# A change to a kernel

A Trainium2 kernel in raw Bass. Each change is traced through the code before it is run; then its result is given, and at the end why.

## The inputs

From the reference program:

~~~python
kernel_name = 'mk_gnn_resnorm_d4_gnn_r8_10e350'
~~~

The reference program's inputs, by name, type and shape:

~~~text
x: float32 [12500, 32]
src: int32 [200000]
dst: int32 [200000]
edge_attr_32: float32 [200000, 32]
edge_attr_4: float32 [200000, 4]
L0_gnn_beta1: float32 [1]
L0_gnn_beta2: float32 [1]
L0_gnn_beta3: float32 [1]
L1_gnn_W1: float32 [32, 64]
L1_gnn_b1: float32 [64]
L1_gnn_W2: float32 [64, 256]
L1_gnn_b2: float32 [256]
L1_gnn_si_w0: float32 [8, 8]
L1_gnn_si_w1: float32 [8, 8]
L2_gnn_lambda_max: float32 [1]
L2_gnn_cheb_W: float32 [96, 32]
L2_gnn_cheb_b: float32 [32]
L2_gnn_src_W: float32 [32, 32]
L2_gnn_src_b: float32 [32]
L2_gnn_dst_W: float32 [32, 32]
L2_gnn_dst_b: float32 [32]
L2_gnn_attn: float32 [1, 32]
L3_gnn_W_l_in: float32 [64, 32]
L3_gnn_b_l_in: float32 [64]
L3_gnn_W_r_in: float32 [64, 32]
L3_gnn_W_l_out: float32 [32, 64]
L3_gnn_b_l_out: float32 [32]
L3_gnn_W_r_out: float32 [32, 64]
~~~

## The kernel

This version passes the check below. Parts that the changes do not touch are left out, as marked.

~~~python
import concourse.bass as bass
from concourse import mybir
from contextlib import ExitStack, contextmanager
from itertools import count
F32 = mybir.dt.float32
BF16 = mybir.dt.bfloat16
I32 = mybir.dt.int32
ALU = mybir.AluOpType
ACT = mybir.ActivationFunctionType
AX = mybir.AxisListType
P = 128
N = 12500
E = 200000
D = 32
NT = (N + P - 1) // P
NP = NT * P
EP, EC = 125, E // 125
U = 16
# ... lines 19 to 22 left out
AW = 36
# ... lines 24 to 52 left out
def over(ap, n, shape):
    return ap.unsqueeze(n).broadcast_to(shape)
def build(nc, A, out):
    ctx = ExitStack()
    with ctx:
        def sb(name, shape, dt=F32):
            return ctx.enter_context(sbuf(nc, name, shape, dt))
        def dram(name, shape, dt):
            return nc.dram_tensor(name, shape, dt, kind="Internal").ap()
        table = dram("table", (NP, W), F32)
        order = dram("order", (NP, 4), I32)
        srcw = dram("srcw", (E + U, 1), I32)
        attw = dram("attw", (E + U, AW), F32)
        recs = dram("recs", (MAXU, P, RW), I32)
        ident = sb("ident", [P, P])
        tri = sb("tri", [P, P])
        onesq = sb("onesq", [P, P])
        iota16 = sb("iota16", [P, U])
        nid = sb("nid", [P, NT], I32)
        degf = sb("degf", [P, NT])
        startf = sb("startf", [P, NT])
        kmax = sb("kmax", [P, NT])
        place = sb("place", [P, NT], I32)
        tcol = sb("tcol", [P, NT], I32)
        ulim = sb("ulim", [P, NT + 1], I32)
        ulimf = sb("ulimf", [P, NT + 1])
        ucnt = sb("ucnt", [P, 2], I32)
        x = sb("x", [P, NT, D])
        row = sb("row", [P, NT, W])
        agg = sb("agg", [P, NT, D + 1])
        aux = sb("aux", [P, NT, D])
        mx = sb("mx", [P, NT])
        small = sb("small", [P, 6, NT])
        g = sb("g", [P, B, U, W])
        rec = sb("rec", [P, B, RW], I32)
        rs = sb("rs", [P, 2, G7, W])
        big = sb("big", [P, NT * 96])
        negbeta = sb("negbeta", [P, 3])
        selfw = sb("selfw", [D, D])
        w1 = sb("w1", [P, 2, P])
        w2 = sb("w2", [P, 4, 64])
# ... lines 94 to 100 stand in the diff
        cb = sb("cb", [P, D])
        fw = sb("fw", [D, 2 * D])
        fb = sb("fb", [P, 2 * D])
        att = sb("att", [P, D])
        win_ = sb("w_in", [2 * D, MH])
        bin_ = sb("b_in", [P, MH])
        wout = sb("w_out", [MH, 2 * D])
        bout = sb("b_out", [P, D])
        WEIGHT_LOADS = 1 + 24 + 4 + 2 * 5 + 4 + 8 + 6
        tally = ctx.enter_context(nc.semaphore("tally"))
        s_attr = ctx.enter_context(nc.semaphore("attributes_copied"))
        def make_constants():
            with phase(nc, "iota_done", "const_loaded") as (iota_done, const_loaded), \
                    sbuf(nc, "io", [P, P], I32) as io, sbuf(nc, "pc", [P, 1], I32) as pc, \
                    sbuf(nc, "iof", [P, P], F32) as iof, sbuf(nc, "pcf", [P, 1], F32) as pcf, \
                    sbuf(nc, "zero", [P, AW * U], F32) as zero, nc.Block() as block:
                @block.gpsimd
                def _(pool):
                    nc.gpsimd.iota(io[:], [[1, P]], base=0, channel_multiplier=0)
                    nc.gpsimd.iota(pc[:], [[0, 1]], base=0, channel_multiplier=1)
                    nc.gpsimd.iota(place[:], [[1, NT]], base=0, channel_multiplier=NT)
                    nc.gpsimd.iota(tcol[:], [[1, NT]], base=0, channel_multiplier=0)
                    pool.drain().then_inc(iota_done, 1)
                @block.vector
                def _(dve):
                    nc.vector.memset(onesq[:], 1.0)
                    nc.vector.memset(g[:], 0.0)
                    nc.vector.memset(row[:], 0.0)
                    nc.vector.memset(zero[:], 0.0)
                    nc.vector.memset(selfw[:], 0.0)
                    nc.vector.memset(w1[:], 0.0)
                    nc.vector.memset(ones3[:], 1.0)
                    dve.drain()
                    nc.vector.memset(row[:, :, ONE:ONE + 1], 1.0).then_inc(iota_done, 1)
                    dve.wait_ge(iota_done, 2)
# ... lines 136 to 150 left out
        def edges_by_target(unsorted, first, dst_i, hi, lo, iob):
            names = ("cut", "counted", "turned", "looked_up", "placed", "rows_loaded", "rows_left", "src_stored", "attr_stored", "copied")
            with ExitStack() as st:
                s2 = lambda n, sh, dt=F32: st.enter_context(sbuf(nc, n, sh, dt))
                ps = lambda n, sh, dt=F32: st.enter_context(psum(nc, n, sh, dt))
# ... lines 156 to 169 left out
                rows = s2("rows", [EP, AW])
# ... lines 171 to 176 left out
                with phase(nc, *names) as sem, nc.Block() as block:
                    cut, counted, turned, looked_up, placed, rows_loaded, rows_left, src_stored, attr_stored, copied = sem
                    @block.sync
                    def _(sp):
                        sp.dma_start(src_all[:], A["src"].rearrange("(p c) -> p c", c=EC)).then_inc(copied, 16)
                        sp.wait_ge(copied, 16)
                        with sp.If(flag(sp) > 0):
                            with sp.Fori(0, EC) as j:
                                sp.wait_ge(rows_left, j + 1)
                                sp.dma_start(rows[:], by_col[bass.ds(j, 1), :, :].rearrange("c p f -> p (c f)")).then_inc(rows_loaded, 16)
# ... lines 187 to 195 left out
                    def _(dve):
                        dve.wait_ge(copied, 16)
                        with dve.If(flag(dve) > 0):
# ... lines 199 to 204 left out
                            with dve.Fori(0, EC) as j:
# ... lines 206 to 221 left out
                                nc.vector.tensor_reduce(place[:, 0:1], same[:], axis=AX.X, op=ALU.add)
# ... lines 223 to 225 left out
                                nc.vector.tensor_reduce(place[:, 1:2], sel[:], axis=AX.X, op=ALU.add)
# ... lines 227 to 237 left out
                            with pe.Fori(0, EC) as j:
                                pe.wait_ge(cut, j + 1)
                                nc.tensor.matmul(targets[:], onesq[0:EP, 0:EP], diag[:], start=True, stop=True)
                                nc.tensor.matmul(added[:], oh_hi[:], oh_lo[:], start=True, stop=True)
                                nc.tensor.transpose(ohtp[:, 0:EP], oh_hi[:], identb[0:EP, 0:EP]).then_inc(counted, 1)
                                pe.wait_ge(turned, j + 1)
                                nc.tensor.matmul(found[:], hi_t[:], free[:], start=True, stop=True).then_inc(looked_up, 1)
                        with pe.Else():
                            pe.drain()
                    @block.gpsimd
                    def _(pool):
                        with pool.If(flag(pool) > 0):
                            pool.sem_inc(rows_left, 1)
                            with pool.Fori(0, EC) as j:
                                pool.wait_ge(placed, j + 1)
                                pool.wait_ge(rows_loaded, 16 * (j + 1))
                                pool.sem_inc(tally, 1)
                                nc.gpsimd.indirect_dma_start(out=srcw, out_offset=bass.IndirectOffsetOnAxis(ap=place_i[:, 0:1], axis=0),
                                                             in_=src_col[:], in_offset=None).then_inc(src_stored, 16)
                                nc.gpsimd.indirect_dma_start(out=attw, out_offset=bass.IndirectOffsetOnAxis(ap=place_i[:, 0:1], axis=0),
                                                             in_=rows[:], in_offset=None).then_inc(attr_stored, 16)
                                pool.wait_ge(src_stored, 16 * (j + 1))
                                pool.wait_ge(attr_stored, 16 * (j + 1))
                                pool.sem_inc(rows_left, 1)
                        with pool.Else():
                            pool.drain()
        def load_weights(act, weights_loaded):
            act.dma_start(selfw[0:8, 0:8], A["si_w0"]).then_inc(weights_loaded, 16)
            for m in range(3):
                for i in range(8):
                    act.dma_start(selfw[8 + 3 * i + m:9 + 3 * i + m, 8 + 8 * m:16 + 8 * m], A["si_w1"][i:i + 1, :]).then_inc(weights_loaded, 16)
            for c in range(4):
                act.dma_start(w1[D * c:D * (c + 1), c % 2, MH * (c // 2):MH * (c // 2 + 1)], A["W1"]).then_inc(weights_loaded, 16)
            w2_in = A["W2"].rearrange("h (k c) -> h k c", k=4)
            b2_in = A["b2"].rearrange("(z k c) -> z k c", z=1, k=4)
# ... lines 273 to 281 stand in the diff
                           (fb[:, 0:D], spread(A["src_b"], D)), (fb[:, D:2 * D], spread(A["dst_b"], D)),
                           (att[:], A["attn"].broadcast_to([P, D])), (small[:, 5, 4:5], spread(A["lambda_max"], 1)),
                           (win_[0:D, :], A["W_l_in_T"]), (win_[D:2 * D, :], A["W_r_in_T"]), (bin_[:], spread(A["b_l_in"], MH)),
# ... lines 285 to 292 stand in the diff
                nc.vector.tensor_copy(b2b[:, k], left)
                dve.drain()
                nc.vector.tensor_tensor(left, left, b2b[:, k], ALU.subtract)
                nc.vector.tensor_scalar(b2t[:, k], b2b[:, k], ident[0:3, k:k + 1], None, ALU.mult)
# ... lines 297 to 303 stand in the diff
            with pe_ctx:
                s = lambda n, sh, dt=F32: pe_ctx.enter_context(sbuf(nc, n, sh, dt))
                ps = lambda n, sh: pe_ctx.enter_context(psum(nc, n, sh, F32))
                dst_i = s("dst_i", [EP, EC], I32)
                next_i = s("next_i", [EP, EC], I32)
                part_i = s("part_i", [EP, EC], I32)
                falls = s("falls", [EP, 1])
                unsorted = s("unsorted", [P, 1], I32)
                hi = s("hi", [EP, EC], BF16)
                lo = s("lo", [EP, EC], BF16)
                iob = s("iob", [P, P], BF16)
                ioi = s("ioi", [P, P], I32)
                iobs = big[0:EP, 0:P * CH // 2].bitcast(BF16).rearrange("p (n c) -> p n c", c=CH)
                ohh = s("ohh", [EP, 2, NT, CH], BF16)
                ohl = s("ohl", [EP, 2, P, CH], BF16)
                zb = s("zb", [EP, P], BF16)
                hist = ps("hist", [NT, P])
                with phase(nc, "dst_loaded", "onehot", "used", "hist_zero", "iota_ready", "weights_loaded") as \
                        (dst_loaded, onehot, used, hist_zero, iota_ready, weights_loaded), nc.Block() as block:
                    @block.scalar
                    def _(act):
                        load_weights(act, weights_loaded)
                    @block.sync
                    def _(sp):
                        sp.dma_start(dst_i[:], A["dst"].rearrange("(p c) -> p c", c=EC)).then_inc(dst_loaded, 16)
                        sp.dma_start(next_i[0:EP - 1, :], A["dst"][1:1 + (EP - 1) * EC].rearrange("(p c) -> p c", c=EC)).then_inc(dst_loaded, 16)
                        sp.dma_start(next_i[EP - 1:EP, 0:EC - 1], A["dst"][E - EC + 1:E].rearrange("(p c) -> p c", p=1)).then_inc(dst_loaded, 16)
                        sp.dma_start(next_i[EP - 1:EP, EC - 1:EC], A["dst"][E - 1:E].rearrange("(p c) -> p c", p=1)).then_inc(dst_loaded, 16)
                    @block.gpsimd
                    def _(pool):
                        nc.gpsimd.iota(ioi[:], [[1, P]], base=0, channel_multiplier=0).then_inc(iota_ready, 1)
                    @block.vector
                    def _(dve):
                        nc.vector.memset(zb[:], 0.0).then_inc(hist_zero, 1)
                        dve.wait_ge(iota_ready, 1)
                        nc.vector.tensor_copy(iob[:], ioi[:])
                        nc.vector.tensor_copy(iobs, over(ioi[0:EP, :], 2, [EP, P, CH]))
# ... lines 341 to 343 left out
                        nc.vector.tensor_reduce(falls[:], part_i[:], axis=AX.X, op=ALU.add)
# ... lines 345 to 353 left out
                        with dve.Fori(0, EC // (2 * CH)) as it:
                            for h in range(2):
# ... lines 356 to 358 left out
                                nc.vector.tensor_tensor(ohh[:, h], iobs[:, 0:NT],
                                                        over(hi[:, bass.ds(c0, CH)], 1, [EP, NT, CH]), ALU.is_equal)
                                nc.vector.tensor_tensor(ohl[:, h], iobs,
                                                        over(lo[:, bass.ds(c0, CH)], 1, [EP, P, CH]), ALU.is_equal)
# ... lines 363 to 366 left out
                    def _(pe):
# ... lines 368 to 370 left out
                        with pe.Fori(0, EC // (2 * CH)) as it:
                            for h in range(2):
                                pe.wait_ge(onehot, 2 * it + h + 1)
                                pe.sem_inc(tally, 1)
                                for c in range(CH):
                                    last = nc.tensor.matmul(hist[:], ohh[:, h, :, c], ohl[:, h, :, c], start=False, stop=False)
                                last.then_inc(used, 1)
                        nc.tensor.matmul(hist[:], zb[:, 0:NT], zb[:], start=False, stop=True)
                with ExitStack() as st:
                    s2 = lambda n, sh, dt=F32: st.enter_context(sbuf(nc, n, sh, dt))
# ... lines 381 to 397 left out
                    with phase(nc, "counted", "summed", "node_iota") as (counted, summed, node_iota), nc.Block() as block:
# ... lines 399 to 404 left out
                        def _(dve):
# ... lines 406 to 410 left out
                            nc.vector.tensor_reduce(cnt[:, SPLIT:SPLIT + 1], deg[:], axis=AX.X, op=ALU.add)
# ... lines 412 to 415 left out
                            nc.vector.tensor_tensor(oh, over(iocl[:], 2, [NT, SPLIT, P]), over(cls[:], 1, [NT, SPLIT, P]), ALU.is_equal)
                            dve.drain()
                            nc.vector.tensor_reduce(cnt[:, 0:SPLIT], oh, axis=AX.X, op=ALU.add)
# ... lines 419 to 438 left out
                            nc.vector.tensor_tensor(cum[:], cum[:], over(base[:], 2, [NT, SPLIT, P]), ALU.add)
# ... lines 440 to 442 left out
                            nc.vector.tensor_reduce(pos[:], cum[:].rearrange("p b l -> p l b"), axis=AX.X, op=ALU.add)
# ... lines 444 to 458 left out
                    with phase(nc, "staged0", "staged1", "free0", "free1", "stored0", "stored1") as sem, nc.Block() as block:
# ... lines 460 to 470 left out
                        def _(pool):
                            for h in range(2):
                                pool.sem_inc(free[h], 1)
                            with pool.Fori(0, P // (2 * C8)) as it:
                                for h in range(2):
                                    pool.wait_ge(staged[h], 2 * it + 2)
                                    pool.sem_inc(tally, 1)
                                    for c in range(C8):
                                        nc.gpsimd.indirect_dma_start(
                                            out=order, out_offset=bass.IndirectOffsetOnAxis(ap=ix[:, h, c:c + 1], axis=0),
# ... lines 481 to 485 left out
        def load_order():
            with ExitStack() as st:
                s2 = lambda n, sh, dt=F32: st.enter_context(sbuf(nc, n, sh, dt))
# ... lines 489 to 497 left out
                with phase(nc, "order_loaded", "deg_ready", "transposed", "diag_ready", "spread") as \
# ... lines 499 to 503 left out
                    def _(dve):
# ... lines 505 to 513 left out
                        nc.vector.tensor_reduce(kcol[:], tps[:], axis=AX.X, op=ALU.max)
# ... lines 515 to 547 left out
        def write_records():
            with sbuf(nc, "ixs", [P, G7], I32) as ixs, sbuf(nc, "xs", [P, G7, D], F32) as xs, \
# ... lines 550 to 558 left out
                def _(dve):
# ... lines 560 to 563 left out
                    with dve.Fori(0, record_groups(dve)) as it:
                        ts = []
                        for b in range(BR):
                            last = dve.value_load(ulim[0:1, bass.ds(dve.snap(tile, min_val=0, max_val=NT - 1) + 1, 1)], min_val=0, max_val=1 << 20)
                            with dve.If(last == it * BR + b):
# ... lines 569 to 574 left out
                        for b, t in enumerate(ts):
# ... lines 576 to 582 left out
                        for b, t in enumerate(ts):
# ... lines 584 to 595 left out
                def _(pool):
                    with pool.Fori(0, record_groups(pool)) as it:
                        for b in range(BR):
                            pool.wait_ge(base_ready, BR * it + b + 1)
                            pool.sem_inc(tally, 1)
                            nc.gpsimd.indirect_dma_start(out=win[:, b], out_offset=None, in_=srcw,
                                                         in_offset=bass.IndirectOffsetOnAxis(ap=bi[:, b:b + 1], axis=0)).then_inc(window[b], 16)
                        with pool.If(it < NG):
                            pool.wait_ge(nodes_named, it + 1)
                            pool.sem_inc(tally, 1)
                            for c in range(G7):
                                nc.gpsimd.indirect_dma_start(out=xs[:, c], out_offset=None, in_=A["x"],
                                                             in_offset=bass.IndirectOffsetOnAxis(ap=ixs[:, c:c + 1], axis=0),
# ... lines 609 to 631 left out
        def scatter_rows(dest, width, bound=None, beside=None):
            more = {} if bound is None else {"bounds_check": bound, "oob_is_err": False}
            with phase(nc, "staged0", "staged1", "stored0", "stored1") as sem, nc.Block() as block:
# ... lines 635 to 645 left out
                def _(pool):
                    with pool.Fori(0, NG // 2) as it:
                        for h in range(2):
                            pool.wait_ge(staged[h], 16 * (it + 1))
                            pool.sem_inc(tally, 1)
                            for c in range(G7):
                                nc.gpsimd.indirect_dma_start(
                                    out=dest, out_offset=bass.IndirectOffsetOnAxis(ap=rs[:, h, c, ID:ID + 1].bitcast(I32), axis=0),
# ... lines 654 to 674 left out
        def gather_unit(pool, it, h, full, got):
# ... lines 676 to 678 left out
            for c in range(U):
                with pool.If(nk > c):
                    nc.gpsimd.indirect_dma_start(out=g[:, h, c], out_offset=None, in_=table,
                                                 in_offset=bass.IndirectOffsetOnAxis(ap=rec[:, h, c:c + 1], axis=0)).then_inc(got, 16)
# ... lines 683 to 691 left out
        def sum_rows(dve, values, keep, t, h, valid, wp, red, cols):
            nc.vector.tensor_tensor(wp[:, h, :, 0:cols], values[:, :, 0:cols], over(keep, 2, [P, U, cols]), ALU.mult)
            dve.drain()
            nc.vector.tensor_reduce(red[:, h, 0:cols], wp[:, h, :, 0:cols].rearrange("p c f -> p f c"), axis=AX.X, op=ALU.add)
# ... lines 696 to 699 left out
        def gather_sum(then, after_root=None):
            with sbuf(nc, "valid", [P, B, U], F32) as valid, sbuf(nc, "wp", [P, B, U, D + 1], F32) as wp, \
                    sbuf(nc, "red", [P, B, D + 1], F32) as red, \
# ... lines 703 to 719 left out
                def _(dve):
                    nc.vector.memset(agg[:], 0.0)
                    dve.drain()
                    total = [dve.alloc_register(unique(nc, f"rows{h}")) for h in range(B)]
# ... lines 724 to 726 left out
                    with dve.Fori(0, groups(dve)) as it:
                        for h in range(B):
# ... lines 729 to 731 left out
                            sum_rows(dve, g[:, h], valid[:, h], t, h, valid, wp, red, D)
                            own = agg[:, bass.ds(t, 1), 0:D].rearrange("p a f -> p (a f)")
                            nc.vector.tensor_tensor(own, own, red[:, h, 0:D], ALU.add)
# ... lines 735 to 742 left out
        def gather_attend(logits, then, after_root, place_sources=False):
            with sbuf(nc, "valid", [P, B, U], F32) as valid, sbuf(nc, "wp", [P, B, U, D + 1], F32) as wp, \
                    sbuf(nc, "red", [P, B, D + 1], F32) as red, sbuf(nc, "lg", [P, B, U], F32) as lg, \
                    sbuf(nc, "pr", [P, B, U], F32) as pr, sbuf(nc, "st", [P, B, 4], F32) as st, \
# ... lines 747 to 780 left out
                def _(act):
                    with act.Fori(0, groups(act)) as it:
                        for h in range(B):
                            act.wait_ge(logits_ready, B * it + h + 1)
                            act.sem_inc(tally, 1)
                            nc.scalar.activation(pr[:, h], lg[:, h], ACT.Exp, bias=st[:, h, 1:2], scale=-1.0)
# ... lines 787 to 790 left out
                def _(dve):
                    total = [dve.alloc_register(unique(nc, f"rows{h}")) for h in range(B)]
# ... lines 793 to 795 left out
                    with dve.Fori(0, groups(dve)) as it:
                        for h in range(B):
# ... lines 798 to 802 left out
                            logits(dve, h, over(mine, 1, [P, U, D]), wp[:, h], lg[:, h], valid[:, h])
                            dve.drain()
                            m_t = mx[:, bass.ds(t, 1)]
                            nc.vector.tensor_reduce(st[:, h, 3:4], lg[:, h], axis=AX.X, op=ALU.min)
# ... lines 807 to 813 left out
                            sum_rows(dve, g[:, h], pr[:, h], t, h, valid, wp, red, D + 1)
                            own = agg[:, bass.ds(t, 1), :].rearrange("p a f -> p (a f)")
                            nc.vector.scalar_tensor_tensor(own, own, st[:, h, 2:3], red[:, h, :], ALU.mult, ALU.add)
# ... lines 817 to 827 left out
        def node_product(source, kin, weight, m, finish, store=None):
            with sbuf(nc, "stage", [P, 2, G7, kin], F32) as stage, sbuf(nc, "xt", [kin, 2, G7 * P], F32) as xt, \
# ... lines 830 to 866 left out
                def _(pe):
                    def turn(i, h):
                        pe.wait_ge(staged, i + 1)
                        pe.sem_inc(tally, 1)
                        for c in range(G7):
                            last = nc.tensor.transpose(tp[:, h, c * P:(c + 1) * P], stage[:, h, c], ident[:])
                        last.then_inc(transposed, 1)
                    def multiply(i, h):
# ... lines 875 to 878 left out
                        for c in range(G7):
                            last = nc.tensor.matmul(po[:, h, c * m:(c + 1) * m], xt[:, h, c * P:(c + 1) * P], weight, start=True, stop=True)
                        last.then_inc(product, 1)
# ... lines 882 to 913 left out
        own = row[:, :, 0:D]
        def moments(dve):
            nc.vector.tensor_reduce(small[:, 2], scratch, axis=AX.X, op=ALU.add)
# ... lines 917 to 919 left out
            nc.vector.tensor_tensor(x[:], scratch, over(small[:, 2], 2, [P, NT, D]), ALU.subtract)
# ... lines 921 to 923 left out
            nc.vector.tensor_reduce(small[:, 3], scratch, axis=AX.X, op=ALU.add)
            dve.drain()
            nc.vector.tensor_scalar(small[:, 0], small[:, 3], 1.0 / D, EPS_LN, ALU.mult, ALU.add)
        def divide(dve):
            nc.vector.reciprocal(small[:, 2], small[:, 1])
            dve.drain()
            nc.vector.tensor_tensor(x[:], x[:], over(small[:, 2], 2, [P, NT, D]), ALU.mult)
            dve.drain()
        def divide_to_row(dve):
            divide(dve)
            nc.vector.tensor_copy(own, x[:])
# ... lines 935 to 949 left out
        def square(dve):
            nc.vector.tensor_tensor(scratch, own, own, ALU.mult)
            dve.drain()
            nc.vector.tensor_reduce(small[:, 0], scratch, axis=AX.X, op=ALU.add)
            dve.drain()
            nc.vector.tensor_scalar(small[:, 0], small[:, 0], EPS_NORM ** 2 / 100, None, ALU.max)
        def first_square(dve):
            nc.vector.tensor_copy(own, x[:])
            dve.drain()
            square(dve)
        def divide_and_square(dve):
            nc.vector.reciprocal(small[:, 2], agg[:, :, D])
            dve.drain()
            nc.vector.tensor_tensor(own, agg[:, :, 0:D], over(small[:, 2], 2, [P, NT, D]), ALU.mult)
# ... lines 964 to 972 left out
        def start_with_self(r):
            def start(dve):
                nc.vector.tensor_copy(beta, negbeta[:, bass.ds(r, 1)])
                nc.vector.tensor_tensor(aux[:], own, over(small[:, 3], 2, [P, NT, D]), ALU.mult)
# ... lines 977 to 980 left out
                nc.vector.tensor_reduce(mx[:], scratch, axis=AX.X, op=ALU.add)
# ... lines 982 to 984 left out
        def cosine(dve, h, mine, wp, lg, valid):
            nc.vector.tensor_tensor(wp[:, :, 0:D], g[:, h, :, 0:D], mine, ALU.mult)
            dve.drain()
            nc.vector.tensor_reduce(lg, wp[:, :, 0:D], axis=AX.X, op=ALU.add)
# ... lines 989 to 996 left out
        def attended_sum(dve):
            nc.vector.tensor_tensor(scratch, x[:], own, ALU.add)
# ... lines 999 to 1002 left out
        node_product(x, D, selfw[:], D, lambda dve, tiles, prod: nc.vector.tensor_copy(lin[:, tiles, :], prod), store="ready")
# ... lines 1004 to 1013 left out
        def divide_and_scale(dve):
            divide(dve)
            nc.vector.tensor_tensor(own, x[:], over(dinv, 2, [P, NT, D]), ALU.mult)
        edge_messages(nc, locals(), messages_in, divide_and_scale)
        cat = big[:].rearrange("p (t f) -> p t f", f=3 * D)
        with ExitStack() as st:
            hc = st.enter_context(sbuf(nc, "hc", [P, NT, D], F32))
            store_table(beside=lambda dve: nc.vector.tensor_copy(cat[:, :, 0:D], x[:]))
            def first_term(dve):
                c1 = cat[:, :, D:2 * D]
                nc.vector.tensor_tensor(c1, agg[:, :, 0:D], over(dinv, 2, [P, NT, D]), ALU.mult)
# ... lines 1025 to 1028 left out
                nc.vector.tensor_tensor(own, c1, over(dinv, 2, [P, NT, D]), ALU.mult)
            gather_sum(first_term)
            store_table()
            def second_term(dve):
                c2 = cat[:, :, 2 * D:3 * D]
                nc.vector.tensor_tensor(c2, agg[:, :, 0:D], over(dinv, 2, [P, NT, D]), ALU.mult)
# ... lines 1035 to 1042 left out
            def relu_bias(dve, tiles, prod):
                nc.vector.tensor_tensor(hc[:, tiles, :], prod, over(cb[:], 1, [P, G7, D]), ALU.add)
# ... lines 1045 to 1047 left out
            def both(dve, tiles, prod):
                nc.vector.tensor_tensor(row[:, tiles, 0:D], prod[:, :, 0:D], over(fb[:, 0:D], 1, [P, G7, D]), ALU.add)
                nc.vector.tensor_tensor(aux[:, tiles, :], prod[:, :, D:2 * D], over(fb[:, D:2 * D], 1, [P, G7, D]), ALU.add)
            node_product(hc, D, fw[:], 2 * D, both, store="made")
            def additive(dve, h, mine, wp, lg, valid):
# ... lines 1053 to 1057 left out
                nc.vector.tensor_tensor(e, e, over(att[:], 1, [P, U, D]), ALU.mult)
                dve.drain()
                nc.vector.tensor_reduce(lg, e, axis=AX.X, op=ALU.add)
                dve.drain()
                masked(dve, lg, valid, -1.0)
            def attended(dve):
                nc.vector.tensor_scalar(small[:, 2], agg[:, :, D], 0.0, None, ALU.is_equal)
                dve.drain()
                nc.vector.tensor_tensor(small[:, 2], small[:, 2], agg[:, :, D], ALU.add)
                dve.drain()
                nc.vector.reciprocal(small[:, 3], small[:, 2])
                dve.drain()
                nc.vector.tensor_tensor(scratch, agg[:, :, 0:D], over(small[:, 3], 2, [P, NT, D]), ALU.mult)
                dve.drain()
                nc.vector.tensor_tensor(scratch, scratch, x[:], ALU.add)
                dve.drain()
                moments(dve)
            gather_attend(additive, attended, divide_to_row)
        ax = big[:, 0:NT * 2 * D].rearrange("p (t f) -> p t f", f=2 * D)
        with ExitStack() as st:
            hid = st.enter_context(sbuf(nc, "hid", [P, NT, MH], F32))
            store_table(beside=lambda dve: nc.vector.tensor_copy(ax[:, :, D:2 * D], x[:]))
            gather_sum(lambda dve: nc.vector.tensor_copy(ax[:, :, 0:D], agg[:, :, 0:D]))
            def relu_in(dve, tiles, prod):
                nc.vector.tensor_tensor(hid[:, tiles, :], prod, over(bin_[:], 1, [P, G7, MH]), ALU.add)
                dve.drain()
                nc.vector.tensor_scalar(hid[:, tiles, :], hid[:, tiles, :], 0.0, None, ALU.max)
            node_product(ax, 2 * D, win_[:], MH, relu_in)
            def outs(dve, tiles, prod):
                nc.vector.tensor_copy(row[:, tiles, 0:D], prod[:, :, 0:D])
                nc.vector.tensor_tensor(aux[:, tiles, :], prod[:, :, D:2 * D], over(bout[:], 1, [P, G7, D]), ALU.add)
            node_product(hid, MH, wout[:], 2 * D, outs, store="made")
            def last_sum(dve):
                nc.vector.tensor_tensor(scratch, agg[:, :, 0:D], aux[:], ALU.add)
                dve.drain()
                nc.vector.tensor_tensor(scratch, scratch, x[:], ALU.add)
                dve.drain()
                moments(dve)
            gather_sum(last_sum, divide_to_row)
        scatter_rows(out, D, bound=N - 1)
def edge_messages(nc, v, then, after_root):
    tally, g, rec, agg, iota16, attw, ident = (v[k] for k in ("tally", "g", "rec", "agg", "iota16", "attw", "ident"))
    s_attr, root = v["s_attr"], v["root"]
# ... lines 1101 to 1124 stand in the diff
        names = v["NAMES"] + [f"attr{b}" for b in range(B)] + \
            ["packed", "turned", "turned_copied", "hidden", "hidden_relu", "weights", "weights_used", "squares", "roots"]
        with phase(nc, *names) as sem, nc.Block() as block:
            full, used, got, attr = (sem[B * k:B * (k + 1)] for k in range(4))
            packed, turned, turned_copied, hidden, hidden_relu, weights, weights_used, squares, roots = sem[4 * B:]
            @block.sync
            def _(sp):
                with sp.Fori(0, groups(sp)) as it:
                    for h in range(B):
                        load_record(sp, it, h, full[h], used[h])
            @block.gpsimd
            def _(pool):
                pool.wait_ge(s_attr, 16)
                with pool.Fori(0, groups(pool)) as it:
                    for h in range(B):
                        pool.wait_ge(full[h], 16 * (it + 1))
                        pool.sem_inc(tally, 1)
                        nc.gpsimd.indirect_dma_start(out=ea[:, h].rearrange("p a b -> p (a b)"), out_offset=None, in_=attw,
                                                     in_offset=bass.IndirectOffsetOnAxis(ap=rec[:, h, R_BASE:R_BASE + 1], axis=0)).then_inc(attr[h], 16)
                        gather_unit(pool, it, h, full[h], got[h])
            @block.tensor
            def _(pe):
                def turn(nk, h, s, n):
                    with pe.If(nk > 4 * s):
                        pe.wait_ge(turned_copied, n + 1)
                        pe.sem_inc(tally, 1)
                        nc.tensor.transpose(etp[:, s % 2, 0:P], ep[:, h % 2, 4 * s * D:4 * (s + 1) * D], ident[:]).then_inc(turned, 1)
                    with pe.Else():
                        pe.drain().then_inc(turned, 1)
                def hide(nk, s, n):
                    with pe.If(nk > 4 * s):
                        pe.wait_ge(turned_copied, n + 3)
                        pe.wait_ge(hidden_relu, n + 1)
                        for c in range(2):
                            last = nc.tensor.matmul(hps[:, s % 2, c * P:(c + 1) * P], w1[:, c], et[:, s % 2], start=True, stop=True)
                        last.then_inc(hidden, 1)
                    with pe.Else():
                        pe.drain().then_inc(hidden, 1)
                def weigh(nk, s, n):
# ... lines 1164 to 1175 stand in the diff
                pe.sem_inc(turned, 5)
                pe.sem_inc(hidden, 2)
                pe.sem_inc(weights, 4)
                with pe.Fori(0, groups(pe)) as it:
                    for h in range(B):
                        pe.wait_ge(packed, B * it + h + 1)
                        pe.sem_inc(tally, 1)
                        nk = pe.value_load(rec[0:1, h, R_NK:R_NK + 1], min_val=0, max_val=U)
                        n = S * (B * it + h)
                        turn(nk, h, 0, n)
                        for s in range(1, S):
                            turn(nk, h, s, n + s)
                            hide(nk, s - 1, n + s - 1)
                        hide(nk, S - 1, n + S - 1)
                        for s in range(S):
                            weigh(nk, s, n + s)
            @block.scalar
            def _(act):
                def copy(nk, s, n):
                    act.wait_ge(turned, n + 6)
                    act.wait_ge(hidden, n + 1)
                    act.sem_inc(tally, 1)
                    with act.If(nk > 4 * s):
                        nc.scalar.copy(et[:, s % 2], etp[:, s % 2, 0:P]).then_inc(turned_copied, 1)
                    with act.Else():
                        act.drain().then_inc(turned_copied, 1)
                def relu(nk, s, n):
                    act.wait_ge(hidden, n + 3)
                    act.wait_ge(weights, n + 1)
                    act.sem_inc(tally, 1)
                    with act.If(nk > 4 * s):
                        nc.scalar.activation(ht[:, s].rearrange("p c n -> p (c n)"), hps[:, s % 2, 0:2 * P], ACT.Relu, bias=b1[:, 0:1]).then_inc(hidden_relu, 1)
                    with act.Else():
                        act.drain().then_inc(hidden_relu, 1)
                act.sem_inc(turned_copied, 2)
                act.sem_inc(hidden_relu, 2)
                with act.Fori(0, groups(act)) as it:
                    for h in range(B):
                        act.wait_ge(full[h], 16 * (it + 1))
                        act.sem_inc(tally, 1)
                        nk = act.value_load(rec[0:1, h, R_NK:R_NK + 1], min_val=0, max_val=U)
                        n = S * (B * it + h)
                        act.wait_ge(attr[h], 16 * (it + 1))
                        act.wait_ge(turned, n + 1)
                        nc.scalar.activation(ep[:, h % 2].rearrange("p (c f) -> p c f", f=D), ea[:, h, :, 0:D], ACT.Copy).then_inc(packed, 1)
                        copy(nk, 0, n)
                        for s in range(1, S):
                            copy(nk, s, n + s)
                            relu(nk, s - 1, n + s - 1)
                        relu(nk, S - 1, n + S - 1)
                root(act, squares, roots)
            @block.vector
            def _(dve):
                nc.vector.memset(agg[:], 0.0)
                nc.vector.memset(t1[:], 0.0)
                nc.vector.memset(part[:], 0.0)
                dve.drain()
                total = [dve.alloc_register(unique(nc, f"rows{h}")) for h in range(B)]
                for h in range(B):
                    dve.reg_mov(total[h], 0)
                    dve.sem_inc(used[h], 1)
                dve.sem_inc(weights_used, 2)
                def numbers(h, it):
                    dve.wait_ge(full[h], 16 * (it + 1))
                    dve.sem_inc(tally, 1)
                    return (dve.value_load(rec[0:1, h, R_TILE:R_TILE + 1], min_val=0, max_val=NT - 1),
                            dve.value_load(rec[0:1, h, R_NK:R_NK + 1], min_val=0, max_val=U))
                with dve.Fori(0, groups(dve)) as it:
                    following = numbers(0, it)
                    for h in range(B):
                        t, nk = following
                        dve.reg_add(total[h], total[h], nk)
# ... lines 1248 to 1264 stand in the diff
                            dve.wait_ge(weights, n + 5)
# ... lines 1266 to 1283 stand in the diff
                        if h + 1 < B:
                            following = numbers(h + 1, it)
                        dve.drain()
# ... lines 1287 to 1299 stand in the diff
                then(dve)
                dve.drain().then_inc(squares, 1)
                dve.wait_ge(roots, 1)
                after_root(dve)
_PLAIN = {
    "x": "x", "src": "src", "dst": "dst", "W1": "L1_gnn_W1", "b1": "L1_gnn_b1", "W2": "L1_gnn_W2", "b2": "L1_gnn_b2",
    "si_w0": "L1_gnn_si_w0", "si_w1": "L1_gnn_si_w1", "lambda_max": "L2_gnn_lambda_max", "cheb_W": "L2_gnn_cheb_W",
    "cheb_b": "L2_gnn_cheb_b", "src_W": "L2_gnn_src_W", "src_b": "L2_gnn_src_b", "dst_W": "L2_gnn_dst_W",
    "dst_b": "L2_gnn_dst_b", "attn": "L2_gnn_attn", "b_l_in": "L3_gnn_b_l_in", "b_l_out": "L3_gnn_b_l_out",
}
_TURNED = {"W_l_in_T": "L3_gnn_W_l_in", "W_r_in_T": "L3_gnn_W_r_in", "W_l_out_T": "L3_gnn_W_l_out", "W_r_out_T": "L3_gnn_W_r_out"}
def kernel(**inputs):
    import numpy as np
    import concourse.bacc as bacc
    from concourse.bass_utils import run_bass_kernel_spmd
    arrays = {name: np.ascontiguousarray(inputs[of]) for name, of in _PLAIN.items()}
    arrays |= {name: np.ascontiguousarray(np.asarray(inputs[of]).T) for name, of in _TURNED.items()}
    arrays["betas"] = np.concatenate([np.asarray(inputs[f"L0_gnn_beta{i}"]) for i in (1, 2, 3)])
    arrays["attr"] = np.concatenate([np.asarray(inputs["edge_attr_32"]), np.asarray(inputs["edge_attr_4"])], axis=1)
    nc = bacc.Bacc("TRN2", target_bir_lowering=False, num_devices=1)
    aps = {n: nc.dram_tensor(f"in_{n}", a.shape, mybir.dt.from_np(a.dtype), kind="ExternalInput").ap() for n, a in arrays.items()}
    out = nc.dram_tensor("out_x", (N, D), F32, kind="ExternalOutput").ap()
    build(nc, aps, out)
    r = run_bass_kernel_spmd(nc, [{f"in_{n}": a for n, a in arrays.items()}], core_ids=[0])
    return r.results[0]["out_x"]
~~~

## The check

Each version is built for the chip and then run in the instruction-level simulator with its race detector on. The run must end, and the outputs must be finite and agree with the reference within bounds. A version can fail by a data race, a semaphore race, a deadlock, NaN or inf, wrong values, a read of memory that it has not written, or a refusal by the build. The simulator fills memory that was never written with NaN and refuses most reads of bytes that still belong to an earlier tile. The race detector takes semaphore waits and drains, with what follows from them, as order. Queue order serves between TensorE's matmuls and transposes, except in the row-tile case below; on another engine it does not order a compute instruction's write after an earlier compute instruction's read, whatever the distance. It also counts as data races, when nothing orders them, two engines on one PSUM bank and 32-partition quadrant, reads included; two matmuls from different row tiles of one tiling mode into one bank and quadrant; and two Pool instructions in which different Q7 cores both read or both write the same 16 partitions, the cores being counted from each operand's start partition. A wait on an engine's compute instruction covers its earlier compute instructions. Most reads of SBUF or PSUM bytes last written under another tensor's name are refused, padding included.

## Change 1, to the kernel above

~~~diff
--- before.py
+++ after.py
@@ -94,7 +94,7 @@
         b1 = sb("b1", [P, 1])
         b2 = sb("b2", [3, 4, 64])
         b2b = sb("b2b", [3, 3, 4 * 64], BF16)
-        b2s = sb("b2s", [3, 2, 4 * 64], BF16)
+        b2s = sb("b2s", [3, 4, 4, 64], BF16)
         b2t = sb("b2t", [3, 3, 4 * 64])
         ones3 = sb("ones3", [3, P], BF16)
         cw = sb("cw", [3 * D, D])
@@ -273,9 +273,9 @@
             for half in range(2):
                 rows = slice(MH * half, MH * (half + 1))
                 act.dma_start(b1[rows], A["b1"].rearrange("(a b) -> a b", b=1)).then_inc(weights_loaded, 16)
-                for k, of in enumerate((0, 3, 1, 2)):
+                for k, of in enumerate((1, 0, 3, 2)):
                     act.dma_start(w2[rows, k], w2_in[:, of]).then_inc(weights_loaded, 16)
-            for k, of in enumerate((0, 3, 1, 2)):
+            for k, of in enumerate((1, 0, 3, 2)):
                 act.dma_start(b2[:, k], b2_in[:, of].broadcast_to([3, 64])).then_inc(weights_loaded, 16)
             spread = lambda a, n: a.rearrange("(a b) -> a b", a=1).broadcast_to([P, n])
             for to, of in ((cw[:], A["cheb_W"]), (cb[:], spread(A["cheb_b"], D)), (fw[:, 0:D], A["src_W"]), (fw[:, D:2 * D], A["dst_W"]),
@@ -285,8 +285,8 @@
                            (wout[:, 0:D], A["W_l_out_T"]), (wout[:, D:2 * D], A["W_r_out_T"]), (bout[:], spread(A["b_l_out"], D))):
                 act.dma_start(to, of).then_inc(weights_loaded, 16)
         def prepare_weights(dve):
-            nc.vector.tensor_scalar(w2[:, 1], w2[:, 1], 1.0 / 3 ** 0.5, None, ALU.mult)
-            nc.vector.tensor_scalar(b2[:, 1], b2[:, 1], 1.0 / 3 ** 0.5, None, ALU.mult)
+            nc.vector.tensor_scalar(w2[:, 2], w2[:, 2], 1.0 / 3 ** 0.5, None, ALU.mult)
+            nc.vector.tensor_scalar(b2[:, 2], b2[:, 2], 1.0 / 3 ** 0.5, None, ALU.mult)
             dve.drain()
             left = b2[:].rearrange("p k c -> p (k c)")
             for k in range(3):
@@ -297,7 +297,7 @@
                 dve.drain()
             nc.vector.tensor_reduce(left, b2t[:].rearrange("p k c -> p c k"), axis=AX.X, op=ALU.add)
             dve.drain()
-            nc.vector.tensor_copy(b2s[:], over(left, 1, [3, 2, 4 * 64]))
+            nc.vector.tensor_copy(b2s[:], over(b2[:], 2, [3, 4, 4, 64]))
         def count_and_order():
             CH = 16
             pe_ctx = ExitStack()
@@ -1101,24 +1101,21 @@
     w1, w2, b1, b2s, ones3 = (v[k] for k in ("w1", "w2", "b1", "b2s", "ones3"))
     groups, load_record, gather_unit, wait_rows = (v[k] for k in ("groups", "load_record", "gather_unit", "wait_rows"))
     S = U // 4
-    w2f = w2[:].rearrange("h k c -> h (k c)")
     with ExitStack() as st:
         s2 = lambda n, sh, dt=F32: st.enter_context(sbuf(nc, n, sh, dt))
         ea = s2("ea", [P, B, U, AW])
         valid = s2("valid", [P, U])
         sh = s2("sh", [P, U, 4])
-        zz = s2("zz", [P, U, 24])
-        v0 = s2("v0", [P, 3, U, 8])
+        zz = s2("zz", [P, 6, U, 8])
         vm = s2("vm", [P, U, 8, 3])
         ep = s2("ep", [P, 2, U * D])
         et = s2("et", [P, 2, P])
         ht = s2("ht", [P, 4, 2, P])
-        p1 = s2("p1", [P, 2, 4, 24, 8])
-        p2 = s2("p2", [P, 2, 3, 32, 8])
+        prod = s2("prod", [P, 2, 6, 4 * 8, 8])
         t1 = s2("t1", [P, U, 8])
         tm = s2("tm", [P, 3, U, 8])
-        part = s2("part", [P, S + 1, D])
-        red = s2("red", [P, D])
+        part = s2("part", [P, S + 1, 5 * 8])
+        red = s2("red", [P, 5 * 8])
         etp = st.enter_context(psum(nc, "etp", [P, 2, 512], F32))
         hps = st.enter_context(psum(nc, "hps", [P, 2, 512], F32))
         wps = st.enter_context(psum(nc, "wps", [P, 2, 4, 256], F32))
@@ -1164,12 +1161,13 @@
                     with pe.If(nk > 4 * s):
                         pe.wait_ge(hidden_relu, n + 3)
                         pe.wait_ge(weights_used, n + 1)
-                        for half in range(2):
-                            nc.tensor.matmul(wps[:, s % 2, 2 * half:2 * half + 2].rearrange("p c k -> p (c k)"), ones3[:],
-                                             b2s[:].rearrange("b c k -> b (c k)"), start=True, stop=False)
-                        for c in (0, 2, 1, 3):
+                        for k in (0, 2):
+                            nc.tensor.matmul(wps[:, s % 2, k:k + 2].rearrange("p k c -> p (k c)"), ones3[:],
+                                             b2s[:, k:k + 2].rearrange("b k c i -> b (k c i)"), start=True, stop=False)
+                        for c, k in ((0, 0), (2, 2), (1, 0), (3, 2), (2, 0), (0, 2), (3, 0), (1, 2)):
                             rows = slice(MH * (c // 2), MH * (c // 2 + 1))
-                            last = nc.tensor.matmul(wps[:, s % 2, c], ht[rows, s, c % 2], w2f[rows], start=False, stop=c % 2 == 1)
+                            last = nc.tensor.matmul(wps[:, s % 2, k:k + 2, c * 64:(c + 1) * 64], ht[rows, s, c % 2], w2[rows, k:k + 2],
+                                                    start=False, stop=(c, k) in ((3, 0), (1, 2)))
                         last.then_inc(weights, 1)
                     with pe.Else():
                         pe.drain().then_inc(weights, 1)
@@ -1248,17 +1246,17 @@
                         dve.wait_ge(attr[h], 16 * (it + 1))
                         dve.wait_ge(got[h], dve.snap(total[h]) * 16)
                         nc.vector.tensor_scalar(valid[:], iota16[:], rec[:, h, R_NV:R_NV + 1].bitcast(F32), None, ALU.is_lt)
-                        nc.vector.tensor_copy(zz[:, :, 16:24], g[:, h, :, 0:8])
+                        nc.vector.tensor_copy(zz[:, 0], g[:, h, :, 0:8])
                         dve.drain()
                         nc.vector.tensor_tensor(sh[:], ea[:, h, :, D:D + 4], over(valid[:], 2, [P, U, 4]), ALU.mult)
                         dve.drain()
                         vec = g[:, h, :, 8:D].rearrange("p c (i m) -> p c i m", m=3)
                         nc.vector.tensor_tensor(vm[:], vec, over(sh[:, :, 1:4], 2, [P, U, 8, 3]), ALU.mult)
-                        nc.vector.tensor_tensor(v0[:].rearrange("p m c i -> p c i m"), vec,
+                        nc.vector.tensor_tensor(zz[:, 3:6].rearrange("p m c i -> p c i m"), vec,
                                                 sh[:, :, 0:1].unsqueeze(3).broadcast_to([P, U, 8, 3]), ALU.mult)
-                        nc.vector.tensor_tensor(zz[:, :, 0:8], g[:, h, :, 0:8], over(sh[:, :, 0], 2, [P, U, 8]), ALU.mult)
-                        dve.drain()
-                        nc.vector.tensor_reduce(zz[:, :, 8:16], vm[:], axis=AX.X, op=ALU.add)
+                        nc.vector.tensor_tensor(zz[:, 1], g[:, h, :, 0:8], over(sh[:, :, 0], 2, [P, U, 8]), ALU.mult)
+                        dve.drain()
+                        nc.vector.tensor_reduce(zz[:, 2], vm[:], axis=AX.X, op=ALU.add)
                         dve.drain()
                         for s in range(S):
                             n = S * (B * it + h) + s
@@ -1266,18 +1264,14 @@
                             dve.sem_inc(tally, 1)
                             with dve.If(nk > 4 * s):
                                 c4 = slice(4 * s, 4 * s + 4)
-                                pa, pb = p1[:, s % 2], p2[:, s % 2]
-                                nc.vector.tensor_tensor(pa, wps[:, s % 2, :, 0:192].rearrange("p c (r o) -> p c r o", o=8),
-                                                        over(zz[:, c4], 3, [P, 4, 24, 8]), ALU.mult)
-                                for m in range(3):
-                                    nc.vector.tensor_tensor(pb[:, m].rearrange("p (c i) o -> p c i o", c=4),
-                                                            wps[:, s % 2, :, 192:256].rearrange("p c (i o) -> p c i o", o=8),
-                                                            over(v0[:, m, c4], 3, [P, 4, 8, 8]), ALU.mult)
+                                pr = prod[:, s % 2]
+                                zs = lambda k: over(zz[:, k:k + 3, c4].rearrange("p k c i -> p k (c i)"), 3, [P, 3, 32, 8])
+                                nc.vector.tensor_tensor(pr[:, 0:3], wps[:, s % 2, 0:3].rearrange("p k (r o) -> p k r o", o=8), zs(0), ALU.mult)
+                                nc.vector.tensor_tensor(pr[:, 3:6], over(wps[:, s % 2, 3].rearrange("p (r o) -> p r o", o=8), 1, [P, 3, 32, 8]), zs(3), ALU.mult)
                                 dve.drain().then_inc(weights_used, 1)
-                                nc.vector.tensor_reduce(part[:, s, 0:8], pa[:, :, 0:16].rearrange("p c r o -> p o c r"), axis=AX.XY, op=ALU.add)
-                                nc.vector.tensor_reduce(t1[:, c4], pa[:, :, 16:24].rearrange("p c i o -> p c o i"), axis=AX.X, op=ALU.add)
-                                nc.vector.tensor_reduce(part[:, s, 8:D].rearrange("p (m o) -> p m o", m=3),
-                                                        pb.rearrange("p m r o -> p m o r"), axis=AX.X, op=ALU.add)
+                                nc.vector.tensor_reduce(part[:, s].rearrange("p (k o) -> p k o", o=8),
+                                                        pr[:, 1:6].rearrange("p k r o -> p k o r"), axis=AX.X, op=ALU.add)
+                                nc.vector.tensor_reduce(t1[:, c4], pr[:, 0].rearrange("p (c i) o -> p c o i", i=8), axis=AX.X, op=ALU.add)
                             with dve.Else():
                                 dve.drain().then_inc(weights_used, 1)
                                 nc.vector.memset(part[:, s], 0.0)
@@ -1287,13 +1281,15 @@
                         for m in range(3):
                             nc.vector.tensor_tensor(tm[:, m], t1[:], over(sh[:, :, 1 + m], 2, [P, U, 8]), ALU.mult)
                         dve.drain()
-                        nc.vector.tensor_reduce(part[:, S, 8:D].rearrange("p (m o) -> p m o", m=3),
+                        nc.vector.tensor_reduce(part[:, S, 16:40].rearrange("p (m o) -> p m o", m=3),
                                                 tm[:].rearrange("p m c o -> p m o c"), axis=AX.X, op=ALU.add)
                         dve.drain()
                         nc.vector.tensor_reduce(red[:], part[:].rearrange("p s f -> p f s"), axis=AX.X, op=ALU.add)
                         dve.drain().then_inc(used[h], 1)
                         own = agg[:, bass.ds(t, 1), 0:D].rearrange("p a f -> p (a f)")
-                        nc.vector.tensor_tensor(own, own, red[:], ALU.add)
+                        nc.vector.tensor_tensor(own, own, red[:, 8:40], ALU.add)
+                        dve.drain()
+                        nc.vector.tensor_tensor(own[:, 0:8], own[:, 0:8], red[:, 0:8], ALU.add)
                 for h in range(B):
                     dve.free_register(total[h])
                 dve.drain()
~~~

### Trace

1. The hunks, in order.
- `b2s` grows from [3, 2, 256] to [3, 4, 4, 64] bf16.
- The load order of the `w2` and `b2` blocks goes from (0, 3, 1, 2) to (1, 0, 3, 2); same number of DMAs on `weights_loaded`.
- The 1/√3 scale moves from slot 1 to slot 2.
- `b2s` is filled from `over(b2[:], 2, [3, 4, 4, 64])`.
- `w2f`, `v0`, `p1`, `p2` go; `zz` becomes [P, 6, U, 8]; `prod` [P, 2, 6, 32, 8] is new; `part` and `red` widen to 40.
- `weigh`: `wps[:, s % 2]` is now indexed (k, c·64); two bias matmuls and eight product matmuls; semaphores `hidden_relu`, `weights_used`, `weights`.
- The `zz` writes move to slots 0, 1, 2, 3:6.
- Two products into `pr`, two reduces into `part[:, s]` and `t1`.
- The tail writes `part[:, S, 16:40]` and adds into `agg` twice.

2. Slots and scale. Block 3 carried the scale in slot 1; in (1, 0, 3, 2) it sits in slot 2, which is the slot now scaled. The old pairing was block 0 with scalar·sh0, block 3 with the `vm` reduce, block 1 with the raw scalar into `t1`, block 2 with `v0`. The new slots 0..3 hold blocks 1, 0, 3, 2, and `zz` slots 0, 1, 2, 3:6 hold raw scalar, scalar·sh0, the `vm` reduce, and vec·sh0. The pairing agrees. The DMA count is still 2·5 + 4, matching `WEIGHT_LOADS`.

3. `b2s`. `left` is a view of `b2`, so after the reduce and `dve.drain()` the tensor `b2` holds the three split rows. The copy gives `b2s[b, k, c, i] = b2[b, k, i]`, all 1024 elements written. `b2s[:, k:k + 2]` flattens to 512 columns in order (k c i), the order of `wps[:, s % 2, k:k + 2]`.

4. PSUM geometry. `wps` is [P, 2, 4, 256] fp32: 4096 bytes per `s % 2`, two banks. Call k = 0:2 bank A and k = 2:4 bank B. Each bias matmul writes 512 columns with `start=True`, clears and sets its whole bank. Each product matmul writes 2 × 64 columns inside one bank and adds. The eight pairs cover c = 0..3 for k = 0 and c = 2, 3, 0, 1 for k = 2: every (c, bank) once. The last write of bank A is (3, 0), of bank B (1, 2); both carry `stop`. The sums are complete.

5. Row tiles. `w1[D * c:D * (c + 1), c % 2, MH * (c // 2):MH * (c // 2 + 1)]` in a [P, 2, P] tensor, and `b1[rows]` filling [P, 1] in two halves, give MH = 64. So `ht[rows, s, c % 2]` and `w2[rows, ...]` start at partition 0 for c = 0, 1 (tile L) and at partition 64 for c = 2, 3 (tile H), with 64 rows each. The Trainium skill, TensorE: Matmul & The Clock Gate, states that the row tile position follows the operands' start partition. All eight outputs span 128 partitions, so all four quadrants.

6. The old loop. With `wps[:, s % 2, c]`, c = 0, 1 lay in bank A and c = 2, 3 in bank B: L wrote only A, H only B. No bank saw two row tiles of the 64-row mode.

7. The new loop by hand, first trip (it = 0, h = 0, s = 0, `nk > 0`):
- (0, 0): L → A, columns 0:64 and 256:320
- (2, 2): H → B
- (1, 0): L → A
- (3, 2): H → B
- (2, 0): H → A, columns 128:192 and 384:448
- (0, 2): L → B
- (3, 0): H → A
- (1, 2): L → B

Does anything order (1, 0), tile L into bank A, against (2, 0), tile H into bank A? The only waits in `weigh` are `pe.wait_ge(hidden_relu, n + 3)` and `pe.wait_ge(weights_used, n + 1)`, both ahead of the bias matmuls. Inside the loop there is no wait and no `pe.drain()`; the single `last.then_inc(weights, 1)` follows the eighth matmul. One intervening matmul of tile H to bank B gives only queue order.

8. The rule. The Trainium skill, PSUM — Partial Sum Buffer, quotes that different row tiles cannot access one bank at the same time and that software has to synchronise them; the collision holds for disjoint columns too. The check excludes row tiles from queue order and counts two matmuls from different row tiles of one tiling mode into one bank and quadrant as a data race. Both have 64 rows and 128 columns, one mode. Bank B repeats it: (3, 2) from H and (0, 2) from L. Middle trips (s = 1, banks of `wps[:, 1]`) and the last trip run the same sequence whenever `nk > 4 * s`. With 200000 edges some unit has `nk > 0`, so the pair is met on every schedule.

9. `wps` against VectorE. The products follow `dve.wait_ge(weights, n + 5)`; with the initial 4, value 5 means the last matmul of n = 0 is done. Both reads of `wps` precede `dve.drain().then_inc(weights_used, 1)`; TensorE at n = 2 waits for 3, that is 2 plus the increment of n = 0. Each product has one PSUM input, with three free dimensions.

10. `prod` reuse. The reduces of s = 0 read `prod[:, 0]`; s = 2 rewrites it. The drain inside s = 1, in either branch, stands between them. Across h, the drains of the tail separate s = 3 from later writes.

11. `zz`. All six slots are written before the `dve.drain()` after the `vm` reduce. `zz[:, k:k + 3, c4]` has c step 8 and i step 1, so (c i) merges into 32 contiguous elements. Its last readers of the previous h precede several drains.

12. `part`, `red`, `agg`. `part[:, s]` holds slot 1 in 0:8, slot 2 in 8:16, m = 0..2 in 16:40. `part[:, S, 0:16]` stays at the zero of `nc.vector.memset(part[:], 0.0)`. `own` (32 wide) takes `red[:, 8:40]`, then `own[:, 0:8]` takes `red[:, 0:8]` after a drain, which reproduces the old sum. The next write of `red` and the next access to `agg` come after the drains at the head of the next h.

13. Space. `prod` is 12288 bytes, equal to `p1` plus `p2` (6144 + 6144). `zz` at 3072 equals the old `zz` plus `v0`. `part` and `red` gain 192 bytes, `b2s` 1024. The total cannot be formed from the printed lines; the growth is 1216 bytes. PSUM is unchanged.

14. Weighing. Values, coverage and semaphore counts hold. The one fault found is that of steps 7 and 8: unordered matmuls from row tiles 0 and 64 into the same bank of `wps`, certain at the first `weigh` with edges. A build refusal over the strided output or the added 1216 bytes is possible but unsupported by the printed lines. The forecast is a data race on PSUM.

Verdict before the run: it fails with a data race (chance of passing: 7 in 100).

### Result

The version failed with a data race.

~~~text
PsumBankConflict: PSUM bank conflict (core 0): PE WRITE(wps_259) and the earlier PE WRITE(wps_259) both use PSUM bank 4, partitions 0-31, and nothing orders them: the earlier instruction is PE instruction #1820 and engine PE is only synchronized with PE instructions through #1811. PSUM collision: two Tensor Engine matmuls from different row tiles (stationary operands at SBUF partitions 0 and 64, tiling mode 64x128) write the same PSUM bank quadrant (partitions 0-127 and 0-127) without ordering. The PE array runs different row tiles of one tiling mode concurrently; on trn2 this is NRT error 1004 (PSUM_COLLISION) at 4 or more fp32 columns per matmul and silently wrong sums at 1-2 columns.
Prior Instruction I-4841 :  PE Matmult out=[dt.float32@wps_259_set+64:[[2048, 128], [256, 2], [1, 64]]] in=[dt.float32@w2_26_set:[[256, 64], [1, 128]], dt.float32@ht_251_set+128:[[1024, 64], [1, 128]]] start_tensor_calc=False stop_tensor_calc=False tile_size=(64, 128) tile_position=(0, 0) 
Current Instruction I-4843 :  PE Matmult out=[dt.float32@wps_259_set+128:[[2048, 128], [256, 2], [1, 64]]] in=[dt.float32@w2_26_set+16384:[[256, 64], [1, 128]], dt.float32@ht_251_set+65536:[[1024, 64], [1, 128]]] start_tensor_calc=False stop_tensor_calc=False tile_size=(64, 128) tile_position=(64, 0) 
~~~

## Trying a fix

Steps 7 and 8 found this. I-4841 is (1, 0), `ht_251_set+128` at tile_position (0, 0); I-4843 is (2, 0) at (64, 0). Both write `wps_259` in bank 4. A repair must complete the first four products before (2, 0), which also separates (3, 2) from (0, 2).

~~~diff
--- before.py
+++ after.py
@@ -1166,4 +1166,6 @@
                                              b2s[:, k:k + 2].rearrange("b k c i -> b (k c i)"), start=True, stop=False)
                         for c, k in ((0, 0), (2, 2), (1, 0), (3, 2), (2, 0), (0, 2), (3, 0), (1, 2)):
+                            if (c, k) == (2, 0):
+                                pe.drain()
                             rows = slice(MH * (c // 2), MH * (c // 2 + 1))
                             last = nc.tensor.matmul(wps[:, s % 2, k:k + 2, c * 64:(c + 1) * 64], ht[rows, s, c % 2], w2[rows, k:k + 2],
~~~

The drain stands after two products per bank. Before it, row tile 0 writes only the first bank and row tile 64 only the second; after it they exchange banks, so no unordered pair shares one. No semaphore count, allocation or value changes, and the slot layout stays. The remaining risks are that the detector might not take a TensorE drain as order between row tiles, or that VectorE's new reads and reduces hide a fault. The traced buffers make the latter unlikely. Chance of passing: 88 in 100.

The patched version passed the check.

The pass confirms that the check takes the drain as order for the two pairs and that no second fault it can find hid behind them; it settles nothing about the chip. The patch cures the fault and keeps the new layout. "must complete the first four products before (2, 0)" is too strong: (2, 0) needs (0, 0) and (1, 0), while (2, 2) and (3, 2) need only precede (0, 2). "row tile 0 writes only the first bank" holds for the products, not the bias matmuls. So "no unordered pair shares one" also holds only among the products: the bias matmul into the second bank and (2, 2) have only queue order between them, as the bias matmul and the product c = 2 had before the change, and the check accepts that.

## Why change 1 failed

The Trainium skill, PSUM — Partial Sum Buffer, gives the rule: different row tiles may not access one bank at once, and software must synchronise them. Before the change, `wps[:, s % 2, c]` kept the products of c = 0, 1 and of c = 2, 3 in separate banks. A chip could be hit too, if the writes overlap: that page records error 1004 at 4 or more fp32 columns. Not run on a chip.

The trace in hindsight. The forecast was right, for the real cause. Step 7 decided it by running the eight matmuls by hand and asking what orders (1, 0) against (2, 0), the pair the message names; step 8 supplied the rule.

Step 5 inferred MH = 64, whose definition is not printed; `tile_size=(64, 128)` agrees with it. The doubts of step 14, a refusal over the strided output or the added 1216 bytes, are settled: the version built and ran. The second pair of step 8, (3, 2) against (0, 2), was not reported, and is ordered in the patched version, whose drain falls between them. Its pass also supports steps 2 to 4 and 9 to 12.

To carry over. When a change re-lays a matmul output in PSUM and the operands are sliced at different start partitions, list bank and row tile for every matmul in issue order. Wherever a bank and quadrant pass from one row tile to another of the same tiling mode, look for a drain or semaphore wait between the two; queue order does not serve.
